# A change to a kernel

A Trainium2 kernel in raw Bass. Each change is traced through the code before it is run; then its result is given, and at the end why.

## The inputs

The reference program's inputs, by name, type and shape:

~~~text
x: float32 [16, 1024, 256]
adj: float32 [16, 1024, 1024]
L0_gnn_W1: float32 [5, 256, 512]
L0_gnn_b1: float32 [5, 512]
L0_gnn_W2: float32 [5, 512, 256]
L0_gnn_b2: float32 [5, 256]
L0_gnn_fusion_w: float32 [5]
L1_gnn_W: float32 [256, 256]
L1_gnn_bW: float32 [256]
L1_gnn_wai: float32 [1, 256]
L1_gnn_bai: float32 [1]
L1_gnn_waj: float32 [1, 256]
L1_gnn_baj: float32 [1]
L2_gnn_eps: float32 [1]
L2_gnn_W1: float32 [256, 512]
L2_gnn_b1: float32 [512]
L2_gnn_W2: float32 [512, 256]
L2_gnn_b2: float32 [256]
L3_gnn_epsilon: float32 []
L3_gnn_W1: float32 [256, 1024]
L3_gnn_b1: float32 [1024]
L3_gnn_rms_weight: float32 [1024]
L3_gnn_W2: float32 [1024, 256]
L3_gnn_b2: float32 [256]
~~~

## The kernel

This version passes the check below. Parts that the changes do not touch are left out, as marked.

~~~python
from contextlib import ExitStack
import concourse.bass as bass
from concourse import mybir
F32 = mybir.dt.float32
F32R = mybir.dt.float32r
ALU = mybir.AluOpType
ACT = mybir.ActivationFunctionType
AX = mybir.AxisListType
P = 128
GRAPHS, NODES, D = 16, 1024, 256
NT = NODES // P
DT = D // P
HALF = 512
CR = 2
HID2, HID3 = 512, 1024
HT2, HT3 = HID2 // P, HID3 // P
LN_EPS, RMS_EPS = 1e-5, 1e-6
SLOPE = 0.2
MASKED, SINK = -9.0e15, -1.0e9
L0_NODES, L0_HID = 25, 512
GROUP_RUNS = [[(0, 25)], [(0, 9)], [(0, 1), (9, 6)], [(6, 3), (12, 3)], [(3, 3), (9, 3)]]
NG = len(GROUP_RUNS)
PAD = 32
PER = P // PAD
T0 = GRAPHS // PER
def group_size(g):
    return sum(n for _, n in GROUP_RUNS[g])
def row(ap):
    return ap.rearrange("(a n) -> a n", a=1)
def adj_resnorm(nc, x, adj, L0_W1, L0_b1, L0_W2, L0_b2, L0_fusion_w, W, bW, wai, bai, waj, baj,
                eps2, L2_W1, L2_b1, L2_W2, L2_b2, eps3, L3_W1, L3_b1, rms_w, L3_W2, L3_b2, out):
    x_l0 = nc.dram_tensor("x_after_l0", (GRAPHS, L0_NODES, D), F32, kind="Internal").ap()
    with ExitStack() as ctx:
        def sb(name, shape, dt=F32, c=ctx):
            return c.enter_context(nc.sbuf_tensor(name, shape, dt))
        def sem(name):
            return ctx.enter_context(nc.semaphore(name))
        ident = sb("ident", [P, P])
        ones = sb("ones", [P, 2])
# ... lines 40 to 55 left out
        banks = [ctx.enter_context(nc.psum_tensor(f"bank{i}", [P, HALF], F32)) for i in range(8)]
# ... lines 57 to 64 left out
def prologue(nc, ctx, sem, banks, ident, ones, WT_hi, WT_lo, W12_hi, W12_lo, W13_hi, W13_lo,
# ... lines 66 to 69 left out
    ROWS = T0 * P
    KH = L0_HID // P
    with ExitStack() as pro:
        def sb(name, shape, dt=F32):
            return pro.enter_context(nc.sbuf_tensor(name, shape, dt))
# ... lines 75 to 94 left out
        AT = sb("AT", [P, NG, T0, P])
        XaT = [sb(f"XaT{g}", [P, DT, GRAPHS * group_size(g)]) for g in range(NG)]
        H1 = sb("H1", [P, 2, KH, T0 * PER, PAD])
        Z = sb("Z", [P, 2, T0, D])
# ... lines 99 to 120 left out
        with nc.Block() as block:
# ... lines 122 to 146 left out
                def column(dst, src):
                    act.dma_start(dst, src).then_inc(s_cload, 16)
# ... lines 149 to 196 left out
            @block.gpsimd
            def _(pool):
                nc.gpsimd.memset(A0[:, 0], 0.0).then_inc(s_zero, 1)
                nc.gpsimd.memset(X0[:], 0.0).then_inc(s_zero, 1)
                nc.gpsimd.memset(ident[:], 0.0).then_inc(s_ident, 1)
                nc.gpsimd.memset(ones[:], 1.0).then_inc(s_ident, 1)
                nc.gpsimd.memset(neg_half[:], -0.5).then_inc(s_ident, 1)
                pool.wait_ge(s_ident, 3)
                nc.gpsimd.affine_select(out=ident[:], in_=ident[:], compare_op=ALU.not_equal, fill=1.0, base=0,
                                        pattern=[[-1, P]], channel_multiplier=1).then_inc(s_ident, 1)
                nc.gpsimd.memset(H1[:], 0.0).then_inc(s_zero, 1)
                pool.wait_ge(s_deg, 1)
                nc.gpsimd.tensor_tensor(dtmp[:], dinv[:], neg_half[:], ALU.pow).then_inc(s_pow, 1)
                for i in range(NG * T0):
                    pool.wait_ge(s_or, i + 1)
                    if i >= T0:
                        pool.wait_ge(s_acc, i - T0 + 1)
                    nc.gpsimd.tensor_tensor(X0[:, i % T0, :], X0[:, i % T0, :], Or[:, i % 2, :],
                                            ALU.add).then_inc(s_acc, 1)
            @block.vector
            def _(dve):
                steps = [0]
                def step(ins):
                    steps[0] += 1
                    ins.then_inc(s_dve, 1)
                    dve.wait_ge(s_dve, steps[0])
# ... lines 223 to 243 left out
                step(nc.vector.tensor_scalar(deg0[:], deg[:], 0.0, None, ALU.is_equal))
                nc.vector.tensor_tensor(dinv[:], deg[:], deg0[:], ALU.add).then_inc(s_deg, 1)
                dve.wait_ge(s_pow, 1)
                step(nc.vector.tensor_scalar(deg0[:], deg0[:], -1.0, 1.0, ALU.mult, ALU.add))
# ... lines 248 to 260 left out
                def bank():
                    dve.wait_ge(s_mm, n[0] + 1)
                    n[0] += 1
                    return banks[(n[0] - 1) % 6]
# ... lines 265 to 271 left out
                src = bank()
                nc.vector.tensor_tensor(c_cols[:], src[:, 0:2], ba[:], ALU.add).then_inc(s_ev, 1)
                dve.wait_ge(s_fus, 1)
                step(nc.vector.reciprocal(fus_r[:], fus_s[:]))
# ... lines 276 to 389 left out
def layers(nc, sb, sem, banks, ident, ones, WT_hi, WT_lo, W12_hi, W12_lo, W13_hi, W13_lo,
# ... lines 391 to 397 left out
    a_hi, a_lo = sb("a_hi", [P, DT, HALF], F32R), sb("a_lo", [P, DT, HALF], F32R)
    hid = sb("hid", [P, HT3, HALF])
    scratch = sb("scratch", [P, NODES])
    sq = scratch[:].rearrange("p (i n) -> p i n", i=2)
# ... lines 402 to 409 left out
    ve, rstd = sb("ve", [P, 4, NT]), sb("rstd", [P, 4, NT])
    qi, qj = sb("qi", [P, NT]), sb("qj", [P, NT])
    ai, aj = sb("ai", [P, NT]), sb("aj", [P, NT])
    shift, floor = sb("shift", [P, NT]), sb("floor", [P, NT])
    top, neg_top = sb("top", [P, NT]), sb("neg_top", [P, NT])
    total, sink, sink_arg = sb("total", [P, NT]), sb("sink", [P, NT]), sb("sink_arg", [P, NT])
    den, rden, covered = sb("den", [P, NT]), sb("rden", [P, NT]), sb("covered", [P, NT])
    ms, rms = sb("ms", [P, 2, 4]), sb("rms", [P, 2, 4])
    held, held_pool = sb("held", [P, 9]), sb("held_pool", [P, 1])
    mvs = [mv0, mv, mv, mv3]
    agg_pair = [banks[0:2], banks[2:4]]
    hid_bank = banks[0:2]
    sum_bank, row_bank = banks[2], banks[3]
    turn_bank = banks[4:6]
    out_bank = banks[6:8]
    s_att_in = [sem(f"adj_rows_loaded{t}") for t in range(NT)]
    s_col_in = [sem(f"adj_cols_loaded{i}") for i in range(CR)]
    s_x_in = [sem(f"x_loaded{t}") for t in range(NT)]
    s_stored = [sem(f"out_stored{t}") for t in range(NT)]
    s_turned = [sem(f"turn_bank_written{i}") for i in range(2)]
    s_turn_hi = [sem(f"turn_bank_hi_taken{i}") for i in range(2)]
    s_turn_free = [sem(f"turn_bank_read{i}") for i in range(2)]
    s_agg, s_a_hi, s_a_lo = sem("agg_done"), sem("a_hi_ready"), sem("a_lo_ready")
    s_hid_mm, s_relu = sem("hidden_bank_written"), sem("hidden2_relu")
    s_sq, s_sq_sum = sem("hidden3_squared"), sem("squares_added")
    s_rms_sum, s_ms, s_rms, s_rms_row = sem("squares_summed"), sem("mean_square"), sem("rms_factor"), sem("rms_row")
    s_scaled, s_silu = sem("hidden_scaled"), sem("hidden_silu")
    s_out, s_res = sem("out_bank_written"), sem("residual_added")
# ... lines 438 to 443 left out
    s_mask, s_leaky, s_masked, s_top, s_exp = sem("mask"), sem("leaky"), sem("masked"), sem("row_tops"), sem("exps")
    s_sink_arg, s_sink, s_den0, s_rden, s_den = (sem("sink_arg"), sem("sink"), sem("den"), sem("rden"),
                                                 sem("denominators"))
    HALF_TILES = range(4)
    USES = 2 * NT + 1
    def turn_att_use(b, k):
        return b * USES + 1 + k
    def turn_aj_use(b):
        return b * USES
    def turn_col_use(b, k):
        return b * USES + 1 + NT + k
    def hi_use(b, k, col):
        return b * 2 * NT + (NT if col else 0) + k
    def agg_count(b, layer, h):
        return b * 6 + 2 * (layer - 1) + h + 1
    def out_count(b, layer, h, j):
        return b * 12 + 4 * (layer - 1) + 2 * h + j + 1
    def hid_count(b, layer, h, m):
        return b * 24 + (h * HT2 if layer == 2 else 2 * HT2 + h * HT3) + m + 1
    def hid3_count(b, h, m):
        return b * 2 * HT3 + h * HT3 + m + 1
    def half_count(b, h):
        return b * 2 + h + 1
    def x_count(b, norm, t):
        return b * 3 * NT + norm * NT + t + 1
    def tiles(h):
        return range(4 * h, 4 * h + 4)
    with nc.Block() as block:
# ... lines 472 to 480 left out
            def load_row(b, t):
                sp.dma_start(att[:, t, :], adj[b, t * P:(t + 1) * P, :]).then_inc(s_att_in[t], 16)
# ... lines 483 to 489 left out
            def store(b, t, buf):
                sp.wait_ge(s_y[3], b * NT + t + 1)
                sp.dma_start(out[b, t * P:(t + 1) * P, :], x_bufs[buf][:, t, :]).then_inc(s_stored[t], 16)
            def next_x(b, t, buf):
                sp.wait_ge(s_stored[t], (b - 1) * 16)
                load_x(b, t, buf)
            def graph(b, buf, first, last):
                load_col(b, 0, first)
                load_col(b, 1, first)
                if first:
                    sp.wait_ge(s_y[0], NT)
                if not first:
                    for t in tiles(0):
                        store(b - 1, t, 1 - buf)
                if not last:
                    for t in tiles(0):
                        if first:
                            load_x(b + 1, t, 1 - buf)
                        else:
                            next_x(b + 1, t, 1 - buf)
                    sp.wait_ge(s_turned[1], turn_att_use(b, NT - 1) + 1)
                    for t in range(4):
                        load_row(b + 1, t)
                if not first:
                    for t in tiles(1):
                        store(b - 1, t, 1 - buf)
                load_col(b, 2)
                if not last:
                    for t in tiles(1):
                        if first:
                            load_x(b + 1, t, 1 - buf)
                        else:
                            next_x(b + 1, t, 1 - buf)
                load_col(b, 3)
                for k in range(4, NT):
                    load_col(b, k)
                    if not last:
                        load_row(b + 1, k)
# ... lines 528 to 541 left out
        def _(pe):
            def turn_free(i, use):
                pe.wait_ge(s_turn_free[i], use)
            def turn_att(b, k):
                for i in range(2):
                    turn_free(i, turn_att_use(b, k))
                    if k == 0 and i == 0:
                        pe.wait_ge(s_exp, (b + 1) * NT)
                    for j in HALF_TILES:
                        mm = nc.tensor.transpose(turn_bank[i][:, j * P:(j + 1) * P],
                                                 att[:, 4 * i + j, k * P:(k + 1) * P], ident[:])
                    mm.then_inc(s_turned[i], 1)
            def turn_col(b, k):
                pe.wait_ge(s_diag, b * NT + k + 1)
                for i in range(2):
                    turn_free(i, turn_col_use(b, k))
                    for j in HALF_TILES:
                        mm = nc.tensor.transpose(turn_bank[i][:, j * P:(j + 1) * P],
                                                 adj_col[:, k % CR, 4 * i + j, :], ident[:])
                    mm.then_inc(s_turned[i], 1)
            def aj_rows(b, first):
                pe.wait_ge(s_aj, b + 1)
                for i in range(2):
                    if not first:
                        turn_free(i, turn_aj_use(b))
                    for j in HALF_TILES:
                        t = 4 * i + j
                        mm = nc.tensor.matmul(turn_bank[i][:, j * P:(j + 1) * P], aj[:, t:t + 1].to_broadcast([P, P]),
                                              ident[:], start=True, stop=True)
                    mm.then_inc(s_turned[i], 1)
            def turned(use):
                for i in range(2):
                    pe.wait_ge(s_turn_free[i], use + 1)
            def x_ready(b, layer, k):
                pe.wait_ge(s_x_lo, x_count(b, layer - 1, k))
            def agg_step(layer, k, h):
                cols = slice(h * HALF, (h + 1) * HALF)
                extra = layer == 2 and k // 4 == h
                for d in range(DT):
                    dst = agg_pair[h][d]
                    hi, lo = x_hi[:, k, d * P:(d + 1) * P], x_lo[:, k, d * P:(d + 1) * P]
                    done = k == NT - 1
                    nc.tensor.matmul(dst[:], hi, mt_hi[:, k, cols], start=k == 0, stop=False)
                    nc.tensor.matmul(dst[:], hi, mt_lo[:, k, cols], start=False, stop=False)
                    mm = nc.tensor.matmul(dst[:], lo, mt_hi[:, k, cols], start=False, stop=done and not extra)
                    if extra:
                        own = dst[:, (k % 4) * P:(k % 4 + 1) * P]
                        nc.tensor.matmul(own, hi, cI2_hi[:], start=False, stop=False)
                        nc.tensor.matmul(own, hi, cI2_lo[:], start=False, stop=False)
                        mm = nc.tensor.matmul(own, lo, cI2_hi[:], start=False, stop=done)
                if k == NT - 1:
                    mm.then_inc(s_agg, 1)
            def a_ready(b, layer, h):
                pe.wait_ge(s_a_lo, agg_count(b, layer, h))
            def out_free(b, layer, h, j):
                n = 4 * (layer - 1) + 2 * h + j
                pe.wait_ge(s_res, b * 12 + n - 1)
            def attention_out(b, h, first):
                a_ready(b, 1, h)
                for j in range(2):
                    if not (first and h == 0):
                        out_free(b, 1, h, j)
                    for t in range(2):
                        dst = out_bank[j][:, t * D:(t + 1) * D]
                        cols = slice((2 * j + t) * P, (2 * j + t + 1) * P)
                        for d in range(DT):
                            for n, (l, r) in enumerate(((a_hi, WT_hi), (a_hi, WT_lo), (a_lo, WT_hi))):
                                mm = nc.tensor.matmul(dst, l[:, d, cols], r[:, d, :], start=(d == 0 and n == 0),
                                                      stop=(d == DT - 1 and n == 2))
                    mm.then_inc(s_out, 1)
            def hidden_tile(b, layer, h, m):
                i = h * (HT2 if layer == 2 else HT3) + m
                if i >= 2:
                    if layer == 2:
                        pe.wait_ge(s_relu, b * 2 * HT2 + i - 1)
                    else:
                        pe.wait_ge(s_sq, b * 2 * HT3 + i - 1)
                w_hi, w_lo = (W12_hi, W12_lo) if layer == 2 else (W13_hi, W13_lo)
                cols = slice(m * P, (m + 1) * P)
                for d in range(DT):
                    for n, (l, r) in enumerate(((w_hi, a_hi), (w_hi, a_lo), (w_lo, a_hi))):
                        mm = nc.tensor.matmul(hid_bank[i % 2][:], l[:, d, cols], r[:, d, :], start=(d == 0 and n == 0),
                                              stop=(d == DT - 1 and n == 2))
                mm.then_inc(s_hid_mm, 1)
            def second_step(b, layer, h, m):
                W2, count = (W22, HT2) if layer == 2 else (W23, HT3)
                if m == 0:
                    for j in range(2):
                        out_free(b, layer, h, j)
                if layer == 2:
                    pe.wait_ge(s_relu, b * 2 * HT2 + h * HT2 + m + 1)
                    src = hid[:, h * HT2 + m, :]
                else:
                    pe.wait_ge(s_silu, hid3_count(b, h, m))
                    src = hid[:, m, :]
                for t in HALF_TILES:
                    mm = nc.tensor.matmul(out_bank[t // 2][:, t % 2 * D:(t % 2 + 1) * D], src[:, t * P:(t + 1) * P],
                                          W2[:, m, :], start=(m == 0 and t % 2 == 0), stop=(m == count - 1 and t % 2 == 1))
                    if m == count - 1 and t % 2 == 1:
                        mm.then_inc(s_out, 1)
            def rms_sum(b, h):
                pe.wait_ge(s_sq_sum, b * 2 * (HT3 - 1) + (h + 1) * (HT3 - 1))
                if h == 0:
                    a_ready(b, 3, 1)
                for j in HALF_TILES:
                    mm = nc.tensor.matmul(sum_bank[:, j:j + 1], sq_sum[:, j * P:(j + 1) * P], ones[:, 0:1],
                                          start=True, stop=True)
                mm.then_inc(s_rms_sum, 1)
            def rms_row(b, h):
                pe.wait_ge(s_rms, half_count(b, h))
                if h == 1:
                    pe.wait_ge(s_scaled, hid3_count(b, 0, HT3 - 1))
                for j in HALF_TILES:
                    mm = nc.tensor.matmul(row_bank[:, j * P:(j + 1) * P],
                                          rms[:, h, j:j + 1].to_broadcast([P, P]), ident[:], start=True, stop=True)
                mm.then_inc(s_rms_row, 1)
            def graph(b, first, last):
                for k in range(NT):
                    if k == 0 and not first:
                        pe.wait_ge(s_sq, b * 2 * HT3)
                    x_ready(b, 1, k)
                    turned(turn_att_use(b, k))
                    agg_step(1, k, 0)
                    if not first and k == 1:
                        rms_sum(b - 1, 1)
                    if not first and k == 3:
                        rms_row(b - 1, 1)
                if not first:
                    for m in range(HT3):
                        second_step(b - 1, 3, 1, m)
                for k in range(4):
                    agg_step(1, k, 1)
                attention_out(b, 0, first)
                for k in range(4, NT):
                    agg_step(1, k, 1)
                turn_col(b, 0)
                turn_col(b, 1)
                attention_out(b, 1, first)
                turn_col(b, 2)
                for k in range(NT - 2):
                    turned(turn_col_use(b, k))
                    x_ready(b, 2, k)
                    for h in range(2):
                        agg_step(2, k, h)
                    if k + 3 < NT:
                        turn_col(b, k + 3)
                for h in range(2):
                    for k in range(NT - 2, NT):
                        turned(turn_col_use(b, k))
                        x_ready(b, 2, k)
                        agg_step(2, k, h)
                if not last:
                    aj_rows(b + 1, False)
                for h in range(2):
                    a_ready(b, 2, h)
                    for m in range(HT2):
                        hidden_tile(b, 2, h, m)
                    for m in range(HT2):
                        second_step(b, 2, h, m)
                for k in range(4):
                    x_ready(b, 3, k)
                    for h in range(2):
                        agg_step(3, k, h)
                for h in range(2):
                    for k in range(4, NT):
                        x_ready(b, 3, k)
                        agg_step(3, k, h)
                a_ready(b, 3, 0)
                for m in range(HT3):
                    hidden_tile(b, 3, 0, m)
                if not last:
                    turn_att(b + 1, 0)
                    turn_att(b + 1, 1)
                rms_sum(b, 0)
                if not last:
                    turn_att(b + 1, 2)
                rms_row(b, 0)
                a_ready(b, 3, 1)
                for m in range(HT3):
                    second_step(b, 3, 0, m)
                    hidden_tile(b, 3, 1, m)
                    if not last and m < 5:
                        turn_att(b + 1, m + 3)
            aj_rows(0, True)
            for k in range(NT):
                turn_att(0, k)
            graph(0, True, False)
            with pe.Fori(0, GRAPHS // 2 - 1) as j:
                graph(j * 2 + 1, False, False)
                graph(j * 2 + 2, False, False)
            graph(GRAPHS - 1, False, True)
            rms_sum(GRAPHS - 1, 1)
            rms_row(GRAPHS - 1, 1)
            for m in range(HT3):
                second_step(GRAPHS - 1, 3, 1, m)
        @block.scalar
        def _(act):
            def turn_hi(b, k, col):
                use = turn_col_use(b, k) if col else turn_att_use(b, k)
                for i in range(2):
                    act.wait_ge(s_turned[i], use + 1)
                    nc.scalar.activation(mt_hi[:, k, i * HALF:(i + 1) * HALF], turn_bank[i][:], ACT.Copy)\
                      .then_inc(s_turn_hi[i], 1)
            def agg_hi(b, layer, h):
                act.wait_ge(s_agg, agg_count(b, layer, h))
                if h == 1:
                    used, count = {1: (s_out, out_count(b, 1, 0, 1)), 2: (s_hid_mm, hid_count(b, 2, 0, HT2 - 1)),
                                   3: (s_hid_mm, hid_count(b, 3, 0, HT3 - 1))}[layer]
                    act.wait_ge(used, count)
                for d in range(DT):
                    ins = nc.scalar.activation(a_hi[:, d, :], agg_pair[h][d][:], ACT.Copy)
                ins.then_inc(s_a_hi, 1)
            def x_high(b, norm, t, buf):
                act.wait_ge(s_y[norm], b * NT + t + 1)
                nc.scalar.activation(x_hi[:, t, :], x_bufs[buf][:, t, :], ACT.Copy).then_inc(s_x_hi, 1)
            def exp(b, t):
                act.wait_ge(s_top, b * NT + t + 1)
                nc.scalar.activation(att[:, t, :], att[:, t, :], ACT.Exp, bias=neg_top[:, t:t + 1],
                                     accum_out=total[:, t:t + 1]).then_inc(s_exp, 1)
            def sink_exp(b):
                act.wait_ge(s_sink_arg, b + 1)
                nc.scalar.activation(sink[:], sink_arg[:], ACT.Exp).then_inc(s_sink, 1)
            def relu(b, h, m):
                act.wait_ge(s_hid_mm, hid_count(b, 2, h, m))
                nc.scalar.activation(hid[:, h * HT2 + m, :], hid_bank[m % 2][:], ACT.Relu,
                                     bias=b12[:, m:m + 1]).then_inc(s_relu, 1)
            def square(b, h, m):
                act.wait_ge(s_hid_mm, hid_count(b, 3, h, m))
                src = hid_bank[m % 2][:]
                nc.scalar.activation(hid[:, m, :], src, ACT.Identity, bias=b13[:, m:m + 1])
                if m == 0:
                    dst = sq_sum[:]
                else:
                    if m >= 3:
                        act.wait_ge(s_sq_sum, b * 2 * (HT3 - 1) + h * (HT3 - 1) + m - 2)
                    elif h == 1:
                        act.wait_ge(s_sq_sum, b * 2 * (HT3 - 1) + HT3 - 1)
                    dst = sq[:, m % 2, :]
                nc.scalar.activation(dst, src, ACT.Square, bias=b13[:, m:m + 1]).then_inc(s_sq, 1)
            def silu(b, h, m):
                act.wait_ge(s_scaled, hid3_count(b, h, m))
                h_m = hid[:, m, :]
                nc.scalar.activation(h_m, h_m, ACT.Silu).then_inc(s_silu, 1)
            def graph(b, buf, first, last):
                if not first:
                    for m in range(HT3):
                        silu(b - 1, 1, m)
                agg_hi(b, 1, 0)
                for t in tiles(0):
                    x_high(b, 1, t, buf)
                agg_hi(b, 1, 1)
                turn_hi(b, 0, True)
                turn_hi(b, 1, True)
                turn_hi(b, 2, True)
                turn_hi(b, 3, True)
                x_high(b, 1, 4, buf)
                x_high(b, 1, 5, buf)
                turn_hi(b, 4, True)
                x_high(b, 1, 6, buf)
                x_high(b, 1, 7, buf)
                for k in range(5, NT):
                    turn_hi(b, k, True)
                agg_hi(b, 2, 0)
                for m in range(HT2):
                    relu(b, 0, m)
                agg_hi(b, 2, 1)
                if not last:
                    exp(b + 1, 0)
                    exp(b + 1, 1)
                for m in range(HT2):
                    relu(b, 1, m)
                for t in tiles(0):
                    x_high(b, 2, t, buf)
                if not last:
                    exp(b + 1, 2)
                    exp(b + 1, 3)
                for t in tiles(1):
                    x_high(b, 2, t, buf)
                if not last:
                    for t in range(4, NT):
                        exp(b + 1, t)
                    sink_exp(b + 1)
                agg_hi(b, 3, 0)
                for m in range(HT3):
                    square(b, 0, m)
                agg_hi(b, 3, 1)
                if not last:
                    turn_hi(b + 1, 0, False)
                    turn_hi(b + 1, 1, False)
                    turn_hi(b + 1, 2, False)
                for m in range(HT3):
                    silu(b, 0, m)
                    square(b, 1, m)
                    if not last and m < 5:
                        turn_hi(b + 1, m + 3, False)
                    if not last:
                        x_high(b + 1, 0, m, 1 - buf)
            for t in range(NT):
                exp(0, t)
            sink_exp(0)
            for k in range(NT):
                x_high(0, 0, k, 0)
                turn_hi(0, k, False)
            graph(0, 0, True, False)
            with act.Fori(0, GRAPHS // 2 - 1) as j:
                graph(j * 2 + 1, 1, False, False)
                graph(j * 2 + 2, 0, False, False)
            graph(GRAPHS - 1, 1, False, True)
            for m in range(HT3):
                silu(GRAPHS - 1, 1, m)
        @block.gpsimd
        def _(pool):
            def rstd_of(b, norm, h):
                pool.wait_ge(s_var[norm], half_count(b, h))
                own = slice(4 * h, 4 * h + 4)
                nc.gpsimd.tensor_tensor(rstd[:, norm, own], ve[:, norm, own], neg_half[:, 0:4], ALU.pow)\
                  .then_inc(s_rstd[norm], 1)
            def x_low(b, norm, t, buf):
                pool.wait_ge(s_x_hi, x_count(b, norm, t))
                nc.gpsimd.tensor_tensor(x_lo[:, t, :], x_bufs[buf][:, t, :], x_hi[:, t, :].bitcast(F32),
                                        ALU.subtract).then_inc(s_x_lo, 1)
            def add_bias(b, norm, t, buf):
                own = x_bufs[buf][:, t, :]
                bias = (b22_row if norm == 1 else b23_row)[:]
                nc.gpsimd.tensor_tensor(own, own, bias, ALU.add).then_inc(s_bias[norm], 1)
            def cover_bias(t):
                nc.gpsimd.tensor_scalar(bias_tmp[:, t % 2, :], bW_row[:], covered[:, t:t + 1], None, ALU.mult)\
                  .then_inc(s_cov, 1)
            def add_covered_biases(b, buf):
                pool.wait_ge(s_den, b + 1)
                nc.gpsimd.tensor_tensor(held_pool[:], ones[:, 0:1], ones[:, 1:2], ALU.add)
                cover_bias(0)
                cover_bias(1)
                for t in range(NT):
                    own = x_bufs[buf][:, t, :]
                    pool.wait_ge(s_cov, b * NT + t + 1)
                    if t > 0:
                        pool.wait_ge(s_bias[0], b * NT + t)
                    nc.gpsimd.tensor_tensor(own, own, bias_tmp[:, t % 2, :], ALU.add).then_inc(s_bias[0], 1)
                    if 1 <= t < NT - 1:
                        cover_bias(t + 1)
            def diagonal(b, k):
                uses = len(range(k % CR, NT, CR))
                pool.wait_ge(s_col_in[k % CR], b * 16 * uses + 16 * (k // CR + 1))
                own = adj_col[:, k % CR, k, :]
                nc.gpsimd.tensor_tensor(own, own, cI3[:], ALU.add).then_inc(s_diag, 1)
            def add_square(b, h, m):
                n = b * 2 * (HT3 - 1) + h * (HT3 - 1) + m
                pool.wait_ge(s_sq, hid3_count(b, h, m))
                if m >= 2:
                    pool.wait_ge(s_sq_sum, n - 1)
                nc.gpsimd.tensor_tensor(sq_sum[:], sq_sum[:], sq[:, m % 2, :], ALU.add).then_inc(s_sq_sum, 1)
            def rms_of(b, h):
                pool.wait_ge(s_ms, half_count(b, h))
                nc.gpsimd.tensor_tensor(rms[:, h, :], ms[:, h, :], neg_half[:, 0:4], ALU.pow).then_inc(s_rms, 1)
            def graph(b, buf, first, last):
                if not first:
                    rms_of(b - 1, 1)
                    rstd_of(b - 1, 3, 0)
                diagonal(b, 0)
                diagonal(b, 1)
                if not last:
                    rstd_of(b + 1, 0, 0)
                if not first:
                    rstd_of(b - 1, 3, 1)
                rstd_of(b, 1, 0)
                for t in tiles(0):
                    x_low(b, 1, t, buf)
                diagonal(b, 2)
                rstd_of(b, 1, 1)
                diagonal(b, 3)
                for t in tiles(1):
                    x_low(b, 1, t, buf)
                    if t < 7:
                        diagonal(b, t)
                diagonal(b, 7)
                for t in range(NT):
                    add_bias(b, 1, t, buf)
                if not last:
                    rstd_of(b + 1, 0, 1)
                rstd_of(b, 2, 0)
                for t in tiles(0):
                    x_low(b, 2, t, buf)
                    add_bias(b, 2, t, buf)
                rstd_of(b, 2, 1)
                for t in tiles(1):
                    x_low(b, 2, t, buf)
                for t in tiles(1):
                    add_bias(b, 2, t, buf)
                for m in range(1, HT3):
                    add_square(b, 0, m)
                rms_of(b, 0)
                for m in range(HT3):
                    if m >= 1:
                        add_square(b, 1, m)
                    if not last:
                        x_low(b + 1, 0, m, 1 - buf)
                if not last:
                    add_covered_biases(b + 1, 1 - buf)
            for h in range(2):
                rstd_of(0, 0, h)
            for t in range(NT):
                x_low(0, 0, t, 0)
            add_covered_biases(0, 0)
            graph(0, 0, True, False)
            with pool.Fori(0, GRAPHS // 2 - 1) as j:
                graph(j * 2 + 1, 1, False, False)
                graph(j * 2 + 2, 0, False, False)
            graph(GRAPHS - 1, 1, False, True)
            rms_of(GRAPHS - 1, 1)
            rstd_of(GRAPHS - 1, 3, 0)
            rstd_of(GRAPHS - 1, 3, 1)
        @block.vector
        def _(dve):
            def hold(place):
                nc.vector.tensor_copy(held[:, place:place + 1], ones[:, 0:1])
            def turn_lo(b, k, col):
                use = hi_use(b, k, col)
                for i in range(2):
                    dve.wait_ge(s_turn_hi[i], use + 1)
                    cols = slice(i * HALF, (i + 1) * HALF)
                    nc.vector.tensor_tensor(mt_lo[:, k, cols], turn_bank[i][:], mt_hi[:, k, cols].bitcast(F32),
                                            ALU.subtract).then_inc(s_turn_free[i], 1)
            def aj_copy(b):
                for i in range(2):
                    dve.wait_ge(s_turned[i], turn_aj_use(b) + 1)
                    cols = slice(i * HALF, (i + 1) * HALF)
                    nc.vector.tensor_copy(aj_row[:, cols], turn_bank[i][:])
                    nc.vector.tensor_scalar(aj_row2[:, cols], turn_bank[i][:], SLOPE, None, ALU.mult)\
                      .then_inc(s_turn_free[i], 1)
            def agg_lo(b, layer, h):
                dve.wait_ge(s_a_hi, agg_count(b, layer, h))
                for d in range(DT):
                    ins = nc.vector.tensor_tensor(a_lo[:, d, :], agg_pair[h][d][:], a_hi[:, d, :].bitcast(F32),
                                                  ALU.subtract)
                ins.then_inc(s_a_lo, 1)
            def residual(b, layer, h, buf):
                x_res = x_bufs[buf]
                for j in range(2):
                    t = 4 * h + 2 * j
                    dve.wait_ge(s_out, out_count(b, layer, h, j))
                    dve.wait_ge(s_bias[layer - 1], b * NT + t + 2)
                    if layer == 1:
                        for i in range(2):
                            ins = nc.vector.scalar_tensor_tensor(
                                out=x_res[:, t + i, :], in0=out_bank[j][:, i * D:(i + 1) * D],
                                scalar=rden[:, t + i:t + i + 1], in1=x_res[:, t + i, :], op0=ALU.mult, op1=ALU.add)
                    else:
                        own = x_res[:, t:t + 2, :].rearrange("p t n -> p (t n)")
                        ins = nc.vector.tensor_tensor(own, out_bank[j][:], own, ALU.add)
                    ins.then_inc(s_res, 1)
            def statistics(b, layer, h, buf):
                mv, stats = mvs[layer], stat0 if layer == 0 else stat
                if layer == 0:
                    for t in tiles(h):
                        dve.wait_ge(s_x_in[t], b * (32 if t == 0 else 16) + (32 if t == 0 else 16))
                else:
                    dve.wait_ge(s_res, out_count(b, layer, h, 1))
                for t in tiles(h):
                    ins = nc.vector.bn_stats(stats[:, t % 4, :], x_bufs[buf][:, t, :])
                ins.then_inc(s_stats[layer], 1)
                dve.wait_ge(s_stats[layer], half_count(b, h))
                hold(2 * layer + h)
                for t in tiles(h):
                    ins = nc.vector.bn_aggr(mv[:, t, :], stats[:, t % 4, :])
                ins.then_inc(s_aggr[layer], 1)
                dve.wait_ge(s_aggr[layer], half_count(b, h))
                own = slice(4 * h, 4 * h + 4)
                nc.vector.tensor_scalar(ve[:, layer, own], mv[:, own, 1], LN_EPS, None, ALU.add).then_inc(s_var[layer], 1)
            def normalize(b, layer, h, buf):
                mv = mvs[layer]
                dve.wait_ge(s_rstd[layer], half_count(b, h))
                for t in tiles(h):
                    own = x_bufs[buf][:, t, :]
                    nc.vector.tensor_scalar(own, own, mv[:, t, 0:1], rstd[:, layer, t:t + 1],
                                            ALU.subtract, ALU.mult).then_inc(s_y[layer], 1)
# ... lines 1018 to 1025 left out
            def attention_columns(b):
                nc.vector.tensor_scalar(aj[:], qj[:], c_cols[:, 1:2], None, ALU.add).then_inc(s_aj, 1)
                nc.vector.tensor_scalar(ai[:], qi[:], c_cols[:, 0:1], None, ALU.add).then_inc(s_ai, 1)
                dve.wait_ge(s_ai, b + 1)
                nc.vector.tensor_scalar(shift[:], ai[:], SLOPE - 1.0, None, ALU.mult)
                nc.vector.tensor_scalar(floor[:], ai[:], -1.0, SINK, ALU.mult, ALU.add).then_inc(s_shift, 1)
            def scores(b, t):
                dve.wait_ge(s_att_in[t], (b + 1) * 16)
                own = att[:, t, :]
                if t == 0:
                    dve.wait_ge(s_shift, b + 1)
                    for i in range(2):
                        dve.wait_ge(s_turn_free[i], turn_aj_use(b) + 1)
                if t > 0:
                    dve.wait_ge(s_masked, b * NT + t)
                nc.vector.tensor_scalar(neg_mask[:], own, 0.0, MASKED, ALU.is_le, ALU.mult).then_inc(s_mask, 1)
                dve.wait_ge(s_mask, b * NT + t + 1)
                nc.vector.scalar_tensor_tensor(out=own, in0=aj_row2[:], scalar=shift[:, t:t + 1],
                                               in1=aj_row[:], op0=ALU.add, op1=ALU.max).then_inc(s_leaky, 1)
                dve.wait_ge(s_leaky, b * NT + t + 1)
                if t == 0:
                    hold(8)
                else:
                    negated_top(b, t - 1)
                nc.vector.tensor_tensor_reduce(out=own, in0=own, in1=neg_mask[:], scale=1.0, scalar=-3.0e38,
                                               op0=ALU.add, op1=ALU.max, accum_out=top[:, t:t + 1]).then_inc(s_masked, 1)
                if t == NT - 1:
                    negated_top(b, t)
            def negated_top(b, t):
                dve.wait_ge(s_masked, b * NT + t + 1)
                nc.vector.tensor_scalar(neg_top[:, t:t + 1], top[:, t:t + 1], floor[:, t:t + 1], -1.0,
                                        ALU.max, ALU.mult).then_inc(s_top, 1)
            def denominators(b):
                dve.wait_ge(s_top, (b + 1) * NT)
                nc.vector.tensor_tensor(sink_arg[:], floor[:], neg_top[:], ALU.add).then_inc(s_sink_arg, 1)
                dve.wait_ge(s_exp, (b + 1) * NT)
                dve.wait_ge(s_sink, b + 1)
                nc.vector.tensor_tensor(den[:], total[:], sink[:], ALU.add).then_inc(s_den0, 1)
                dve.wait_ge(s_den0, b + 1)
                nc.vector.reciprocal(rden[:], den[:]).then_inc(s_rden, 1)
                dve.wait_ge(s_rden, b + 1)
                nc.vector.tensor_tensor(covered[:], total[:], rden[:], ALU.mult).then_inc(s_den, 1)
            def mean_square(b, h):
                dve.wait_ge(s_rms_sum, half_count(b, h))
                nc.vector.tensor_scalar(ms[:, h, :], sum_bank[:, 0:4], 1.0 / HID3, RMS_EPS, ALU.mult, ALU.add)\
                  .then_inc(s_ms, 1)
            def scale_hidden(b, h, m):
                if m == 0:
                    dve.wait_ge(s_rms_row, half_count(b, h))
                h_m = hid[:, m, :]
                nc.vector.scalar_tensor_tensor(out=h_m, in0=h_m, scalar=rms_col[:, m:m + 1], in1=row_bank[:],
                                               op0=ALU.mult, op1=ALU.mult).then_inc(s_scaled, 1)
            def graph(b, buf, first, last):
                if not first:
                    residual(b - 1, 3, 0, 1 - buf)
                    mean_square(b - 1, 1)
                    statistics(b - 1, 3, 0, 1 - buf)
                    for m in range(4):
                        scale_hidden(b - 1, 1, m)
                    normalize(b - 1, 3, 0, 1 - buf)
                    for m in range(4, HT3):
                        scale_hidden(b - 1, 1, m)
                agg_lo(b, 1, 0)
                if not last:
                    statistics(b + 1, 0, 0, 1 - buf)
                    normalize(b + 1, 0, 0, 1 - buf)
                    attention_sums(b + 1, 0, 1 - buf)
                if not first:
                    residual(b - 1, 3, 1, 1 - buf)
                    statistics(b - 1, 3, 1, 1 - buf)
                residual(b, 1, 0, buf)
                statistics(b, 1, 0, buf)
                if not first:
                    normalize(b - 1, 3, 1, 1 - buf)
                normalize(b, 1, 0, buf)
                agg_lo(b, 1, 1)
                turn_lo(b, 0, True)
                turn_lo(b, 1, True)
                residual(b, 1, 1, buf)
                statistics(b, 1, 1, buf)
                turn_lo(b, 2, True)
                turn_lo(b, 3, True)
                normalize(b, 1, 1, buf)
                turn_lo(b, 4, True)
                turn_lo(b, 5, True)
                if not last:
                    statistics(b + 1, 0, 1, 1 - buf)
                turn_lo(b, 6, True)
                if not last:
                    normalize(b + 1, 0, 1, 1 - buf)
                turn_lo(b, 7, True)
                if not last:
                    attention_sums(b + 1, 1, 1 - buf)
                    attention_columns(b + 1)
                agg_lo(b, 2, 0)
                if not last:
                    aj_copy(b + 1)
                    scores(b + 1, 0)
                    scores(b + 1, 1)
                agg_lo(b, 2, 1)
                if not last:
                    scores(b + 1, 2)
                residual(b, 2, 0, buf)
                statistics(b, 2, 0, buf)
                if not last:
                    scores(b + 1, 3)
                normalize(b, 2, 0, buf)
                if not last:
                    scores(b + 1, 4)
                residual(b, 2, 1, buf)
                statistics(b, 2, 1, buf)
                normalize(b, 2, 1, buf)
                if not last:
                    for t in range(5, NT):
                        scores(b + 1, t)
                    denominators(b + 1)
                agg_lo(b, 3, 0)
                agg_lo(b, 3, 1)
                if not last:
                    turn_lo(b + 1, 0, False)
                    turn_lo(b + 1, 1, False)
                mean_square(b, 0)
                if not last:
                    turn_lo(b + 1, 2, False)
                for m in range(HT3):
                    scale_hidden(b, 0, m)
                    if not last and 1 <= m < 6:
                        turn_lo(b + 1, m + 2, False)
            for h in range(2):
                statistics(0, 0, h, 0)
            for h in range(2):
                normalize(0, 0, h, 0)
            for h in range(2):
                attention_sums(0, h, 0)
            attention_columns(0)
            aj_copy(0)
            for t in range(NT):
                scores(0, t)
            denominators(0)
            for k in range(NT):
                turn_lo(0, k, False)
            graph(0, 0, True, False)
            with dve.Fori(0, GRAPHS // 2 - 1) as j:
# ... lines 1169 to 1171 left out
            residual(GRAPHS - 1, 3, 0, 1)
            mean_square(GRAPHS - 1, 1)
            statistics(GRAPHS - 1, 3, 0, 1)
            normalize(GRAPHS - 1, 3, 0, 1)
            for m in range(HT3):
                scale_hidden(GRAPHS - 1, 1, m)
            residual(GRAPHS - 1, 3, 1, 1)
            statistics(GRAPHS - 1, 3, 1, 1)
            normalize(GRAPHS - 1, 3, 1, 1)
_INS = ['x', 'adj', 'L0_gnn_W1', 'L0_gnn_b1', 'L0_gnn_W2', 'L0_gnn_b2', 'L0_gnn_fusion_w', 'L1_gnn_W',
        'L1_gnn_bW', 'L1_gnn_wai', 'L1_gnn_bai', 'L1_gnn_waj', 'L1_gnn_baj', 'L2_gnn_eps', 'L2_gnn_W1',
        'L2_gnn_b1', 'L2_gnn_W2', 'L2_gnn_b2', 'L3_gnn_epsilon', 'L3_gnn_W1', 'L3_gnn_b1',
        'L3_gnn_rms_weight', 'L3_gnn_W2', 'L3_gnn_b2']
def kernel(**inputs):
# ... lines 1186 to 1191 left out
    for name in _INS:
# ... lines 1193 to 1196 left out
        args.append(nc.dram_tensor(f"in_{name}", a.shape, _mybir.dt.from_np(a.dtype), kind="ExternalInput").ap())
    out = nc.dram_tensor("out", (GRAPHS, NODES, D), F32, kind="ExternalOutput").ap()
# ... lines 1199 to 1202 left out
~~~

## The check

Each version is built for the chip and then run in the instruction-level simulator with its race detector on. The run must end, and the outputs must be finite and agree with the reference within bounds. A version can fail by a data race, a semaphore race, a deadlock, NaN or inf, wrong values, a read of memory that it has not written, or a refusal by the build. The simulator fills memory that was never written with NaN and refuses most reads of bytes that still belong to an earlier tile. The race detector takes semaphore waits and drains, with what follows from them, as order. Queue order serves between TensorE's matmuls and transposes, except in the row-tile case below; on another engine it does not order a compute instruction's write after an earlier compute instruction's read, whatever the distance. It also counts as data races, when nothing orders them, two engines on one PSUM bank and 32-partition quadrant, reads included; two matmuls from different row tiles of one tiling mode into one bank and quadrant; and two Pool instructions in which different Q7 cores both read or both write the same 16 partitions, the cores being counted from each operand's start partition. A wait on an engine's compute instruction covers its earlier compute instructions. Most reads of SBUF or PSUM bytes last written under another tensor's name are refused, padding included.

## Change 1, to the kernel above

~~~diff
--- before.py
+++ after.py
@@ -419,7 +419,7 @@
     mvs = [mv0, mv, mv, mv3]
     agg_pair = [banks[0:2], banks[2:4]]
     hid_bank = banks[0:2]
-    sum_bank, row_bank = banks[2], banks[3]
+    sum_bank, row_bank = banks[6], banks[3]
     turn_bank = banks[4:6]
     out_bank = banks[6:8]
     s_att_in = [sem(f"adj_rows_loaded{t}") for t in range(NT)]
@@ -641,15 +641,16 @@
                         mm.then_inc(s_out, 1)
             def rms_sum(b, h):
                 pe.wait_ge(s_sq_sum, b * 2 * (HT3 - 1) + (h + 1) * (HT3 - 1))
-                if h == 0:
-                    a_ready(b, 3, 1)
+                out_free(b, 3, h, 0)
                 for j in HALF_TILES:
                     mm = nc.tensor.matmul(sum_bank[:, j:j + 1], sq_sum[:, j * P:(j + 1) * P], ones[:, 0:1],
                                           start=True, stop=True)
                 mm.then_inc(s_rms_sum, 1)
             def rms_row(b, h):
                 pe.wait_ge(s_rms, half_count(b, h))
-                if h == 1:
+                if h == 0:
+                    a_ready(b, 3, 1)
+                else:
                     pe.wait_ge(s_scaled, hid3_count(b, 0, HT3 - 1))
                 for j in HALF_TILES:
                     mm = nc.tensor.matmul(row_bank[:, j * P:(j + 1) * P],
@@ -672,19 +673,22 @@
                 for k in range(4):
                     agg_step(1, k, 1)
                 attention_out(b, 0, first)
-                for k in range(4, NT):
-                    agg_step(1, k, 1)
+                agg_step(1, 4, 1)
                 turn_col(b, 0)
+                agg_step(1, 5, 1)
+                agg_step(1, 6, 1)
                 turn_col(b, 1)
+                agg_step(1, 7, 1)
+                turn_col(b, 2)
                 attention_out(b, 1, first)
-                turn_col(b, 2)
+                turn_col(b, 3)
                 for k in range(NT - 2):
                     turned(turn_col_use(b, k))
                     x_ready(b, 2, k)
                     for h in range(2):
                         agg_step(2, k, h)
-                    if k + 3 < NT:
-                        turn_col(b, k + 3)
+                    if k + 4 < NT:
+                        turn_col(b, k + 4)
                 for h in range(2):
                     for k in range(NT - 2, NT):
                         turned(turn_col_use(b, k))
@@ -702,26 +706,28 @@
                     x_ready(b, 3, k)
                     for h in range(2):
                         agg_step(3, k, h)
-                for h in range(2):
-                    for k in range(4, NT):
-                        x_ready(b, 3, k)
-                        agg_step(3, k, h)
+                for k in range(4, NT):
+                    x_ready(b, 3, k)
+                    agg_step(3, k, 0)
+                for k in range(4, 6):
+                    agg_step(3, k, 1)
                 a_ready(b, 3, 0)
                 for m in range(HT3):
                     hidden_tile(b, 3, 0, m)
+                for k in range(6, NT):
+                    agg_step(3, k, 1)
+                rms_sum(b, 0)
                 if not last:
                     turn_att(b + 1, 0)
                     turn_att(b + 1, 1)
-                rms_sum(b, 0)
+                rms_row(b, 0)
                 if not last:
                     turn_att(b + 1, 2)
-                rms_row(b, 0)
-                a_ready(b, 3, 1)
                 for m in range(HT3):
                     second_step(b, 3, 0, m)
                     hidden_tile(b, 3, 1, m)
-                    if not last and m < 5:
-                        turn_att(b + 1, m + 3)
+                    if not last and m >= 3:
+                        turn_att(b + 1, m)
             aj_rows(0, True)
             for k in range(NT):
                 turn_att(0, k)
@@ -787,11 +793,11 @@
                     for m in range(HT3):
                         silu(b - 1, 1, m)
                 agg_hi(b, 1, 0)
+                turn_hi(b, 0, True)
+                turn_hi(b, 1, True)
                 for t in tiles(0):
                     x_high(b, 1, t, buf)
                 agg_hi(b, 1, 1)
-                turn_hi(b, 0, True)
-                turn_hi(b, 1, True)
                 turn_hi(b, 2, True)
                 turn_hi(b, 3, True)
                 x_high(b, 1, 4, buf)
@@ -818,10 +824,13 @@
                 for t in tiles(1):
                     x_high(b, 2, t, buf)
                 if not last:
-                    for t in range(4, NT):
+                    for t in range(4, NT - 2):
                         exp(b + 1, t)
+                agg_hi(b, 3, 0)
+                if not last:
+                    exp(b + 1, NT - 2)
+                    exp(b + 1, NT - 1)
                     sink_exp(b + 1)
-                agg_hi(b, 3, 0)
                 for m in range(HT3):
                     square(b, 0, m)
                 agg_hi(b, 3, 1)
@@ -829,12 +838,15 @@
                     turn_hi(b + 1, 0, False)
                     turn_hi(b + 1, 1, False)
                     turn_hi(b + 1, 2, False)
+                silu(b, 0, 0)
+                silu(b, 0, 1)
                 for m in range(HT3):
-                    silu(b, 0, m)
+                    if m + 2 < HT3:
+                        silu(b, 0, m + 2)
                     square(b, 1, m)
-                    if not last and m < 5:
-                        turn_hi(b + 1, m + 3, False)
                     if not last:
+                        if m >= 3:
+                            turn_hi(b + 1, m, False)
                         x_high(b + 1, 0, m, 1 - buf)
             for t in range(NT):
                 exp(0, t)
@@ -867,12 +879,13 @@
             def cover_bias(t):
                 nc.gpsimd.tensor_scalar(bias_tmp[:, t % 2, :], bW_row[:], covered[:, t:t + 1], None, ALU.mult)\
                   .then_inc(s_cov, 1)
-            def add_covered_biases(b, buf):
-                pool.wait_ge(s_den, b + 1)
-                nc.gpsimd.tensor_tensor(held_pool[:], ones[:, 0:1], ones[:, 1:2], ALU.add)
-                cover_bias(0)
-                cover_bias(1)
-                for t in range(NT):
+            def add_covered_biases(b, buf, h):
+                if h == 0:
+                    pool.wait_ge(s_den, b + 1)
+                    nc.gpsimd.tensor_tensor(held_pool[:], ones[:, 0:1], ones[:, 1:2], ALU.add)
+                    cover_bias(0)
+                    cover_bias(1)
+                for t in tiles(h):
                     own = x_bufs[buf][:, t, :]
                     pool.wait_ge(s_cov, b * NT + t + 1)
                     if t > 0:
@@ -900,8 +913,10 @@
                     rstd_of(b - 1, 3, 0)
                 diagonal(b, 0)
                 diagonal(b, 1)
+                add_covered_biases(b, buf, 0)
                 if not last:
                     rstd_of(b + 1, 0, 0)
+                add_covered_biases(b, buf, 1)
                 if not first:
                     rstd_of(b - 1, 3, 1)
                 rstd_of(b, 1, 0)
@@ -934,15 +949,14 @@
                 for m in range(HT3):
                     if m >= 1:
                         add_square(b, 1, m)
-                    if not last:
+                    if not last and m < NT - 1:
                         x_low(b + 1, 0, m, 1 - buf)
                 if not last:
-                    add_covered_biases(b + 1, 1 - buf)
+                    x_low(b + 1, 0, NT - 1, 1 - buf)
             for h in range(2):
                 rstd_of(0, 0, h)
             for t in range(NT):
                 x_low(0, 0, t, 0)
-            add_covered_biases(0, 0)
             graph(0, 0, True, False)
             with pool.Fori(0, GRAPHS // 2 - 1) as j:
                 graph(j * 2 + 1, 1, False, False)
@@ -1095,15 +1109,15 @@
                     statistics(b - 1, 3, 1, 1 - buf)
                 residual(b, 1, 0, buf)
                 statistics(b, 1, 0, buf)
+                turn_lo(b, 0, True)
+                normalize(b, 1, 0, buf)
                 if not first:
                     normalize(b - 1, 3, 1, 1 - buf)
-                normalize(b, 1, 0, buf)
+                turn_lo(b, 1, True)
                 agg_lo(b, 1, 1)
-                turn_lo(b, 0, True)
-                turn_lo(b, 1, True)
+                turn_lo(b, 2, True)
                 residual(b, 1, 1, buf)
                 statistics(b, 1, 1, buf)
-                turn_lo(b, 2, True)
                 turn_lo(b, 3, True)
                 normalize(b, 1, 1, buf)
                 turn_lo(b, 4, True)
@@ -1121,36 +1135,39 @@
                 if not last:
                     aj_copy(b + 1)
                     scores(b + 1, 0)
+                agg_lo(b, 2, 1)
+                if not last:
                     scores(b + 1, 1)
-                agg_lo(b, 2, 1)
-                if not last:
                     scores(b + 1, 2)
                 residual(b, 2, 0, buf)
                 statistics(b, 2, 0, buf)
+                normalize(b, 2, 0, buf)
                 if not last:
                     scores(b + 1, 3)
-                normalize(b, 2, 0, buf)
-                if not last:
-                    scores(b + 1, 4)
                 residual(b, 2, 1, buf)
                 statistics(b, 2, 1, buf)
                 normalize(b, 2, 1, buf)
                 if not last:
-                    for t in range(5, NT):
+                    for t in range(4, NT - 1):
                         scores(b + 1, t)
+                agg_lo(b, 3, 0)
+                if not last:
+                    scores(b + 1, NT - 1)
                     denominators(b + 1)
-                agg_lo(b, 3, 0)
+                mean_square(b, 0)
                 agg_lo(b, 3, 1)
                 if not last:
                     turn_lo(b + 1, 0, False)
                     turn_lo(b + 1, 1, False)
-                mean_square(b, 0)
-                if not last:
-                    turn_lo(b + 1, 2, False)
                 for m in range(HT3):
                     scale_hidden(b, 0, m)
-                    if not last and 1 <= m < 6:
-                        turn_lo(b + 1, m + 2, False)
+                    if not last and m == 1:
+                        turn_lo(b + 1, 2, False)
+                    if not last and m >= 5:
+                        turn_lo(b + 1, m - 2, False)
+                if not last:
+                    for k in range(6, NT):
+                        turn_lo(b + 1, k, False)
             for h in range(2):
                 statistics(0, 0, h, 0)
             for h in range(2):
~~~

### Trace

1. The diff, hunk by hunk.
 - `sum_bank` moves from `banks[2]` to `banks[6]`, which is `out_bank[0]`.
 - `rms_sum` waits `out_free(b, 3, h, 0)` in place of `a_ready`. `rms_row` takes `a_ready(b, 3, 1)` for h=0.
 - PE: `turn_col` 0 to 2 go among `agg_step(1, 4..7, 1)`, and the lead becomes k+4. Layer 3 puts `agg_step(3, 6..7, 1)` after `hidden_tile(b, 3, 0, m)`. `turn_att` 3 to 7 run at m=3 to 7.
 - ACT: column `turn_hi` 0 and 1 precede `x_high`. `agg_hi(b, 3, 0)` precedes exps 6 and 7. Silus lead by two, and row `turn_hi` starts at m=3.
 - Pool: `add_covered_biases` is split and moved into `graph(b)`. `x_low` 7 is rewritten at the tail.
 - DVE: `turn_lo`, `normalize`, `scores`, `agg_lo` and `mean_square` are reordered.

2. Does `rms_sum` hit bank 6 while DVE still reads it? For h=0, n=8 and the wait is `s_res >= 12b+7`. `out_count(b,2,1,0)` is 12b+7, the last residual read of bank 6. For h=1, n=10 and the wait is 12b+9, which is `out_count(b,3,0,0)`. DVE runs `residual(b-1, 3, 0)` before `mean_square(b-1, 1)`, so that count arrives without needing the sum. Both h values close.

3. Can a later product overwrite the sums before `mean_square` reads them? `second_step(b,3,0,0)` follows `rms_row(b,0)`, which waits `s_rms`. Pool raises `s_rms` only after `s_ms`, set by the read of bank 6. For h=1, `rms_row(b-1,1)` at k=3 precedes `second_step(b-1,3,1,0)`. The four `start=True` sums are complete single products, and `second_step` clears the bank's bits at m=0, t=0 and t=2 of its own banks, so no partial sum is lost.

4. `row_bank` is bank 3, also `agg_pair[1][1]`. `rms_row(b,0)` waits `a_ready(b,3,1)`, so the reads by `agg_lo` and, through `s_a_hi`, `agg_hi` are over. The next `agg_step(1,0,1)` follows `second_step(b-1,3,1,7)`, which waits the last silu and thus the last `scale_hidden`. `sq_sum` is rewritten by `square(b,1,0)` only after `hidden_tile(b,3,1,0)`, later on PE than `rms_sum(b,0)`. The Trainium skill's TensorE page says matmuls complete in program order, so this is ordered.

5. Early column turns: does `turn_hi(b,0,True)` overwrite `mt_hi[:,0]` before layer 1 has read it? It waits `s_turned` = 17b+10 from `turn_col(b,0)`, behind `agg_step(1,0..4,1)`. `turn_hi(b,1,True)` waits for `turn_col(b,1)`, behind steps up to 6. `turn_lo` waits `s_turn_hi`. Turns 2 and up follow `agg_hi(b,1,1)`, which waits for all steps. `x_high(b,1,0..3)` waits `s_y[1]`, dependent on `attention_out(b,0)`, issued after `agg_step(1,0..3,1)`. No overlap.

6. Is there a cycle in layer 1? PE `turn_col(b,1)` needs `turn_lo(b,0)`, on DVE after `statistics(b,1,0)`, which needs `attention_out(b,0)` and `s_bias[0]` up to 8b+4. Pool supplies those after diagonals 0 and 1; `s_den` is from the previous graph. The old order raised biases earlier, but nothing before this needs them. `rstd_of(b+1,0,0)` between halves needs `statistics(b+1,0,0)`, ahead of `residual(b,1,0)` on DVE. `turn_col(b,2)` needs diagonal 2, hence Pool's `x_low(b,1,0..3)`, ACT's `x_high` after `turn_hi` 1, and `normalize(b,1,0)`: all precede it.

7. SP reaches `load_col(b,2)` only after storing b-1 tiles 4 to 7, needing `normalize(b-1,3,1)`. That now sits before `turn_lo(b,1)`, while DVE's first need of column 2 is `turn_lo(b,2)`. The body of `load_col` is left out; its slot 0 was last read by `turn_col(b,0)`, already issued. `rstd_of(b,1,1)` precedes diagonal 3 on Pool and needs `attention_out(b,1)`, which precedes `turn_col(b,3)` on PE. Columns 4 to 7 come at k=0 to 3: diagonal 4 follows `x_low` 4, whose `x_high` follows `turn_hi` 3 only, and diagonals 6 and 7 follow `x_high` 6 and 7 after `turn_hi` 4. Order of uses stays 0 to 7, so the counts hold.

8. Covered biases: x is rewritten after `x_low` and `x_high` have read it? `x_low(b,0,7)` waited on `s_x_hi`, and the Pool wait on `s_cov` = 8b+1 or more covers all earlier Pool instructions. `s_den` covers `attention_sums(b)`, whatever its left-out body reads before that increment. Across the split, `cover_bias(4)` is issued at t=3 and t=4 waits 8b+5. `covered` is rewritten by `denominators(b+1)` after `residual(b,1,1)` waited 8b+8, so Pool's reads are over. The same wait chain protects `bias_tmp` for the next graph.

9. Scores and exps: exp 5 needs `negated_top` 5, inside `scores(b+1,6)`, which is in range(4,7), ahead of `agg_lo(b,3,0)`. ACT then raises `s_a_hi`, DVE runs `agg_lo` and scores 7, and exps 6, 7 and the sink follow; `denominators` completes. Exp 1 needs `scores` 2, placed after `agg_lo(b,2,1)`, which ACT has fed before exp 0.

10. Layer 3: `a_hi` is replaced after `hid_count(b,3,0,7)`; `s_agg` for h=1 comes after the hidden tiles, and ACT's squares precede `agg_hi(b,3,1)`. DVE `mean_square(b,0)` precedes `agg_lo(b,3,1)`, but `rms_sum` no longer waits on that `agg_lo`. This is where keeping the old wait would have hung; the removal closes it. Banks 0,1 (`hid_bank`) and open groups in banks 2,3 are separate.

11. The tail by hand: DVE runs scale 0, 1, turn 2, scale 2 to 5, turn 3, scale 6, turn 4, scale 7, turns 5, 6, 7. ACT's m=0 needs scale 2, hence turn 2, whose `turn_hi` is earlier and whose `turn_att` precedes the loop. At m=3 ACT has silu 5, square 3, `turn_hi` 3; `turn_att` 3 needs only turn 2. At m=4, silu 6 needs turn 3, fed at m=3. At m=5, silu 7 needs turn 4, fed at m=4. `turn_att` 7 needs turn 6, fed at m=6. No cycle. `square(b,1,m)` overwrites `hid[:,m]` after `hidden_tile(b,3,1,m)`, behind `second_step(b,3,0,m)`.

12. `x_hi`, `x_lo`, `mt_hi` and `mt_lo` for b+1 are written only behind `agg_hi(b,3,1)` or its followers. The rewritten `x_low` 7 is in the same place as before. `mv` reuse by layer 2 follows `s_stats` waits that cover `normalize(b,1,0)`. The first and last graphs keep every pair of turns and waits.

13. Nothing found stays open in the printed lines. The riskiest new access is `rms_sum` on bank 6, closed by `out_free(b, 3, h, 0)` before it and the `s_rms` wait in `rms_row` after it. The remaining risk lies in left-out helpers such as `load_col`. The forecast is a pass.

Verdict before the run: it passes the check (chance of passing: 88 in 100).

### Result

The version passed the check. It also gave the right result on a Trainium2 chip.

## Why change 1 passed

A near version deadlocked:

~~~text
DeadlockException: Deadlock detected!
simulate(): machine quiescent with 55 timeline(s) still parked — deadlock:
  core 0 I-10224: parked on SemWait { wait: SyncWait { sync_type: semaphore, id: 184, ant_name: Some("normed_l3"), wait_mode: sem_ge_reg, wait_value: None, wait_reg: Some("SP_tmp_957") }, receive_overhead_ns: 0 }
  core 0 I-2191: parked on SemWait { wait: SyncWait { sync_type: semaphore, id: 152, ant_name: Some("a_lo_ready"), wait_mode: sem_ge_imm, wait_value: Some(5), wait_reg: None }, receive_overhead_ns: 29 }
~~~

From that version to this one:

~~~diff
--- before.py
+++ after.py
@@ -825,8 +825,9 @@
                     x_high(b, 2, t, buf)
                 if not last:
-                    for t in range(4, NT - 1):
+                    for t in range(4, NT - 2):
                         exp(b + 1, t)
                 agg_hi(b, 3, 0)
                 if not last:
+                    exp(b + 1, NT - 2)
                     exp(b + 1, NT - 1)
                     sink_exp(b + 1)
~~~

The tightest place is ACT's order around `agg_hi(b, 3, 0)`. `exp(b + 1, t)` waits `s_top`, and `negated_top` for a tile t below 7 runs only inside `scores(b + 1, t + 1)`; that of tile 7 runs at the end of its own `scores`. This version puts scores 4 to 6 before DVE's `agg_lo(b, 3, 0)`, so tops through 5 exist by then. `for t in range(4, NT - 2):` asks for exps 4 and 5 only. ACT then issues `agg_hi(b, 3, 0)`, DVE runs `agg_lo(b, 3, 0)` and scores 7, and tops 6 and 7 follow.

The near version had `range(4, NT - 1)`. Exp 6 waits for `negated_top` 6, inside scores 7, which DVE issues after `agg_lo(b, 3, 0)`. That waits for `s_a_hi` from `agg_hi(b, 3, 0)`, queued on ACT behind exp 6: a cycle. The message shows `a_lo_ready` parked at 5, and `agg_count(0, 3, 0)` is 0 + 4 + 0 + 1 = 5, so PE stands at `a_ready(b, 3, 0)` in the first graph. The `normed_l3` wait on SP is a likely consequence. The two printed waits do not name exp 6; the two versions differ only there. The deciding rule comes from the code (each queue stalls at an unmet wait, and the waits close a loop), and the message confirms the stall.

The trace in hindsight. The forecast was right. Step 9 decided it: exp 5 needs `negated_top` 5 from scores 6, inside `range(4, NT - 1)` on DVE and ahead of `agg_lo(b, 3, 0)`. It did not spell out that one more exp would hang, but its chain is the same. Step 10's remark that the old `a_ready` in `rms_sum` would hang follows from the code: `mean_square(b, 0)` now precedes `agg_lo(b, 3, 1)`. Not run. Step 7 rested on the left-out body of `load_col`, and step 8 on that of `attention_sums`. The pass settles both doubts for the simulator, and the chip run gave the right result.

To carry over. When one engine's conversion is moved ahead of the tail of a softmax loop, work out which tile's score step publishes each top, and check that no exp before the conversion needs a top published after the other engine's wait on that conversion.
